# A change to a kernel

A Trainium2 kernel in raw Bass. Each change is traced through the code before it is run; then its result is given, and at the end why.

## The inputs

From the reference program:

~~~python
kernel_name = 'mk_flamingo_gated_d1_seqx_r4_05d586'
~~~

The reference program's inputs, by name, type and shape:

~~~text
x: float32 [16, 128, 256]
ctx_1024: float32 [16, 128, 256]
fside_BxS2_0: float32 [16, 128]
itok_BxS2_0_7: int32 [16, 128]
mask_BxS2_bf0: bool [16, 128]
g_xattn: float32 [1]
g_ffn: float32 [1]
L0_xattn_Wq: float32 [256, 256]
L0_xattn_Wk_b: float32 [8, 256, 256]
L0_xattn_Wv_b: float32 [8, 256, 256]
L0_xattn_Wo: float32 [256, 256]
L0_xattn_bo: float32 [256]
L0_ffn_w_router: float32 [256]
L0_ffn_W_qkv: float32 [768, 256]
L0_ffn_W_out: float32 [256, 256]
L0_ffn_g1: float32 [256]
L0_ffn_g2: float32 [256]
L0_ffn_W1: float32 [682, 256]
L0_ffn_W2: float32 [682, 256]
L0_ffn_W3: float32 [256, 682]
~~~

## The kernel

This version passes the check below. Parts that the changes do not touch are left out, as marked.

~~~python
import numpy as np
import concourse.bass as bass
from concourse import mybir
from contextlib import ExitStack
F32 = mybir.dt.float32
BF16 = mybir.dt.bfloat16
I32 = mybir.dt.int32
U32 = mybir.dt.uint32
U8 = mybir.dt.uint8
ALU = mybir.AluOpType
ACT = mybir.ActivationFunctionType
AX = mybir.AxisListType
P = 128
B = 16
D = 256
KC = D // P
H = 16
HD = D // H
G = 4
C = H // G
SLOT = P // G
E = 8
NTILE = B + E
DFF = 682
FC = 6
DFFP = FC * P
# ... lines 27 to 30 left out
NS = 2
NB = B // NS
UN = 4
TILE_BITS = P.bit_length() - 1
def at_least(eng, sem, n):
    if not (isinstance(n, int) and n == 0):
        eng.wait_ge(sem, n)
def turns(eng, n, body):
    body(0)
    with eng.Fori(1, n) as i:
        body(i)
def build(nc, x, ctx_in, times, times_t, bucket_t, pad, pad_t, g_x, g_f, wq, wkv, wo, bo,
          w_router, wqkv_t, wout_t, g1, g2, w1t, w2t, w3t, out):
    stack = ExitStack()
    with stack:
        def sb(name, shape, dt=F32):
            return stack.enter_context(nc.sbuf_tensor(name, shape, dt))
        def pair(name, shape, dt=F32):
            return [sb(f"{name}{s}", shape, dt) for s in range(NS)]
        def sem(name):
            return stack.enter_context(nc.semaphore(name))
        def sems(name, n=NS):
            return [sem(f"{name}{s}") for s in range(n)]
# ... lines 54 to 60 left out
        neg_half = sb("neg_half", [P, 2])
# ... lines 62 to 74 left out
        wo_pad = sb("wo_pad", [P, C, D])
# ... lines 76 to 79 left out
        wout_pad = sb("wout_pad", [P, C, D])
        w1_pad = sb("w1_pad", [P, KC, DFFP])
        w2_pad = sb("w2_pad", [P, KC, DFFP])
        w3_pad = sb("w3_pad", [P, FC, D])
# ... lines 84 to 107 left out
        expert_f = sb("expert_f", [1, NTILE])
        expert_i = sb("expert_i", [1, NTILE], I32)
        slot_lo_u = sb("slot_lo_u", [P, B], U32)
        slot_hi_u = sb("slot_hi_u", [P, B], U32)
        slot_lo = sb("slot_lo", [P, B])
        slot_hi = sb("slot_hi", [P, B])
        table_cols = sb("table_cols", [P, NTILE], U32)
        tile_index = sb("tile_index", [P, UN], U32)
        x_sb = pair("x_sb", [P, D])
        kv_index = pair("kv_index", [P, 1], U32)
        kv_raw = pair("kv_raw", [P, 2 * D])
        k_pad = pair("k_pad", [P, H, SLOT])
        v1 = pair("v1", [P, H, SLOT])
        v2 = pair("v2", [P, H, SLOT])
        x_bias = pair("x_bias", [P, D])
        stats = pair("stats", [P, 6])
        mean_var = pair("mean_var", [P, 2])
        pow_in = pair("pow_in", [P, 2])
        pow_out = pair("pow_out", [P, 2])
        any_open = pair("any_open", [P, 1])
        q_rstd = pair("q_rstd", [P, 1])
        neg_l = pair("neg_l", [P, P], BF16)
        neg_t = pair("neg_t", [P, P], BF16)
# ... lines 131 to 134 left out
        q_t = pair("q_t", [P, C, P])
        k_t = pair("k_t", [P, C, P])
        q_aug = pair("q_aug", [P, C, P])
        max_pad = pair("max_pad", [P, C, G, SLOT])
        probs = pair("probs", [P, G, C, P])
# ... lines 140 to 142 left out
        attn_t = pair("attn_t", [P, C, P])
# ... lines 144 to 166 left out
        banks = [stack.enter_context(nc.psum_tensor(f"bank{i}", [P, 512], F32)) for i in range(8)]
        def bank(s, g):
            return banks[4 * s + g]
# ... lines 170 to 189 left out
        table_ready = sem("table_ready")
        index_ready = sem("index_ready")
        ctx_gathered = sems("ctx_gathered", UN)
        ctx_turned = sems("ctx_turned", UN)
        ctx_t_ready = sems("ctx_t_ready", UN)
        kv_in_psum = sems("kv_in_psum", UN)
        kv_copied = sems("kv_copied", UN)
        kv_stored = sems("kv_stored", UN)
        x_loaded = sems("x_loaded")
        kv_index_ready = sems("kv_index_ready")
        kv_gathered = sems("kv_gathered")
        k_pad_ready = sems("k_pad_ready")
        v1_ready = sems("v1_ready")
        v2_ready = sems("v2_ready")
        x_bias_ready = sems("x_bias_ready")
        dve_step = sems("dve_step")
        pow_asked = sems("pow_asked")
        pow_ready = sems("pow_ready")
        masks_ready = sems("masks_ready")
        xn_ready = sems("xn_ready")
        xn_in_psum = sems("xn_in_psum")
        xn_t_ready = sems("xn_t_ready")
        q_in_psum = sems("q_in_psum")
        k_in_psum = sems("k_in_psum")
        v_in_psum = sems("v_in_psum")
        q_t_ready = sems("q_t_ready")
        k_t_ready = sems("k_t_ready")
# ... lines 217 to 222 left out
        pv_ready = sems("pv_ready")
# ... lines 224 to 235 left out
        ff_b_ready = sems("ff_b_ready")
# ... lines 237 to 245 left out
        def _(sp):
            sp.dma_start(bucket_i[:, :], bucket_t).then_inc(bucket_loaded, 16)
            sp.dma_start(wkv_sb[:, :, :, :].rearrange("p a e n -> p (a e n)"), wkv).then_inc(wkv_loaded, 16)
            def load_x(s, it):
                sp.dma_start(x_sb[s][:, :], x[bass.ds(NS * it + s, 1), :, :].rearrange("a p d -> (a p) d")
                             ).then_inc(x_loaded[s], 16)
# ... lines 252 to 262 left out
            sp.dma_start(w2_pad[:, :, 0:DFF], w2t.rearrange("(k p) n -> p k n", p=P)).then_inc(weights_loaded, 16)
# ... lines 264 to 266 left out
            sp.dma_start(w3_pad[:, 0:FC - 1, :], w3t[0:(FC - 1) * P, :].rearrange("(k p) n -> p k n", p=P)).then_inc(weights_loaded, 16)
            sp.wait_ge(dve_const, 1)
            for g in range(G):
                for dst, src in ((wo_pad, wo), (wout_pad, wout_t)):
                    sp.dma_start(dst[SLOT * g:SLOT * g + HD, :, :],
                                 src.rearrange("(c g j) n -> g j c n", c=C, g=G)[g]).then_inc(weights_loaded, 16)
            sp.dma_start(w3_pad[0:DFF - (FC - 1) * P, FC - 1, :], w3t[(FC - 1) * P:DFF, :]).then_inc(weights_loaded, 16)
            with sp.Fori(2, NTILE // UN) as i:
                store_tiles(i)
            def half(it, s, has_x, has_z, more):
                if has_z:
                    sp.wait_ge(out_ready[s], it)
                    sp.dma_start(out[bass.ds(NS * (it - 1) + s, 1), :, :].rearrange("a p d -> (a p) d"), y_out[s][:, :]
                                 ).then_inc(out_stored[s], 16)
                if has_x and more:
                    sp.wait_ge(x_bias_ready[s], it + 1)
                    sp.wait_ge(xn_ready[s], it + 1)
                    load_x(s, it + 1)
            def rows(it, first=False, last=False, more=True):
                for s in range(NS):
                    half(it, s, not last, not first, more)
            rows(0, first=True)
            with sp.Fori(1, NB - 1) as it:
                rows(it)
            rows(NB - 1, more=False)
            rows(NB, last=True)
            for s in range(NS):
                sp.wait_ge(out_stored[s], 16 * NB)
# ... lines 295 to 297 left out
        def _(pool):
# ... lines 299 to 303 left out
            pool.affine_select(out=before_b[:, :], in_=before_b[:, :], compare_op=ALU.is_gt, fill=0.0,
                               base=0, pattern=[[1, P]], channel_multiplier=-1)
            pool.affine_select(out=scan_keep[:, :, :], in_=scan_keep[:, :, :], compare_op=ALU.not_equal, fill=0.0,
                               base=0, pattern=[[0, E], [1, B]], channel_multiplier=0).then_inc(routing_consts, 1)
            pool.iota(token_ids_i[:, :], pattern=[[P, B]], base=0, channel_multiplier=1).then_inc(pool_const, 1)
            pool.iota(tile_marks[:, :], pattern=[[P, B]], base=0, channel_multiplier=0,
                      allow_small_or_imprecise_dtypes=True)
            pool.iota(tile_ids[:, :], pattern=[[1, NTILE]], base=0, channel_multiplier=0,
                      allow_small_or_imprecise_dtypes=True)
            pool.iota(places[:, :], pattern=[[1, P]], base=0, channel_multiplier=0,
# ... lines 314 to 320 left out
            pool.memset(neg_half[:, :], -0.5)
            pool.wait_ge(pool_const, 7)
            pool.affine_select(out=ident[:, :], in_=ident[:, :], compare_op=ALU.not_equal, fill=1.0,
                               base=0, pattern=[[-1, P]], channel_multiplier=1).then_inc(pool_const, 1)
            pool.affine_select(out=later_neg[:, :], in_=later_neg[:, :], compare_op=ALU.is_gt, fill=0.0,
                               base=0, pattern=[[1, P]], channel_multiplier=-1)
            pool.affine_select(out=earlier_neg[:, :], in_=earlier_neg[:, :], compare_op=ALU.is_gt, fill=0.0,
                               base=0, pattern=[[-1, P]], channel_multiplier=1)
            for g in range(G):
                ins = pool.affine_select(out=minus_one_rows[:, :], in_=minus_one_rows[:, :], compare_op=ALU.not_equal,
                                         fill=-1.0, base=-(SLOT * g + HD), pattern=[[0, 1]], channel_multiplier=1)
                ins.then_inc(pool_const, 1)
# ... lines 333 to 346 left out
            def hold():
                pool.wait_ge(table_ready, 1)
            def carry(n):
                at_least(pool, pool_carried, n)
                pool.tensor_tensor(pool_held[:, :], neg_half[0:1, 0:1], neg_half[0:1, 0:1], ALU.add).then_inc(pool_carried, 1)
            def gather_tiles(i):
                hold()
                for j in range(UN):
                    at_least(pool, ctx_gathered[j], 16 * i)
                pool.tensor_copy(tile_index[:, :], table_cols[:, bass.ds(UN * i, UN)]).then_inc(index_ready, 1)
                for j in range(UN):
                    pool.wait_ge(index_ready, i + 1)
                    at_least(pool, ctx_turned[j], i)
                    carry(UN * i + j)
                    pool.indirect_dma_start(out=tile_ctx[j][:, :], out_offset=None, in_=ctx_in,
                                            in_offset=bass.IndirectOffsetOnAxis(ap=tile_index[:, j:j + 1], axis=0)
                                            ).then_inc(ctx_gathered[j], 16)
            turns(pool, NTILE // UN, gather_tiles)
            def gather_kv(s, it):
                pool.tensor_copy(kv_index[s][:, :], slot_u[:, bass.ds(NS * it + s, 1)]).then_inc(kv_index_ready[s], 1)
                pool.wait_ge(kv_index_ready[s], it + 1)
                carry(NTILE + NS * it + s)
                pool.indirect_dma_start(out=kv_raw[s][:, :], out_offset=None, in_=kv_sorted,
# ... lines 370 to 375 stand in the diff
                                 ).then_inc(v1_ready[s], 1)
            def add_bias(s, it):
# ... lines 378 to 423 stand in the diff
            act.dma_start(gates_raw[:, 1:2], g_f.rearrange("(a n) -> a n", a=1).to_broadcast([P, 1])).then_inc(small_loaded, 16)
            act.dma_start(g1_col[:, :], g1).then_inc(small_loaded, 16)
            act.dma_start(g2_col[:, :], g2).then_inc(small_loaded, 16)
            act.dma_start(time_cols[:, :], times_t).then_inc(small_loaded, 16)
            act.dma_start(pad_cols[:, :], pad_t).then_inc(small_loaded, 16)
            act.dma_start(router_row[:, :], w_router.rearrange("(a n) -> a n", a=1).to_broadcast([P, D])).then_inc(small_loaded, 16)
            act.dma_start(bias_row[:, :], bo.rearrange("(a n) -> a n", a=1).to_broadcast([P, D])).then_inc(small_loaded, 16)
# ... lines 431 to 437 left out
            turns(act, NTILE // UN, copy_tiles)
            def three(t):
                return t.rearrange("p (k m) -> p k m", k=KC)
            def copy_xn(s, it):
                act.wait_ge(xn_in_psum[s], it + 1)
                act.activation(xn_t[s][:, :, :], three(bank(s, 0)[:, 0:D]), ACT.Copy).then_inc(xn_t_ready[s], 1)
            def copy_q(s, u):
# ... lines 445 to 453 stand in the diff
                act.activation(v2[s][:, :, 0:HD], bank(s, 3)[:, 0:D].rearrange("p (h d) -> p h d", h=H),
                               ACT.Copy).then_inc(v2_ready[s], 1)
            def exponentials(s, u):
                act.wait_ge(scores_t_ready[s], u + 1)
                for g in (3, 0, 1, 2):
                    act.activation(probs[s][:, g, :, :], bank(s, g)[:, :].rearrange("p (c m) -> p c m", c=C),
                                   ACT.Exp, scale=SCALE).then_inc(probs_ready[s], 1)
            def copy_h(s, it):
                act.wait_ge(h_in_psum[s], it + 1)
                act.activation(h_t[s][:, :, :], three(bank(s, 3)[:, 0:D]), ACT.Copy).then_inc(h_t_ready[s], 1)
            def copy_h2(s, it):
                act.wait_ge(h2_in_psum[s], it + 1)
                act.activation(h2_t[s][:, :, :], three(bank(s, 0)[:, 0:D]), ACT.Copy).then_inc(h2_t_ready[s], 1)
            def tanh_half(s, it):
                act.wait_ge(ff_a_ready[s], it + 1)
# ... lines 469 to 506 stand in the diff
            pe.wait_ge(onehot_ready, 1)
            pe.matmul(banks[6][:, 0:P], before_b[:, :], onehot_b[:, :, :], start=True, stop=True)
            pe.matmul(banks[7][:, 0:P], ones_b[:, :], onehot_b[:, :, :], start=True, stop=True).then_inc(counts_ready, 1)
            for b in range(B):
                if b % 4 == 0:
                    pe.wait_ge(places_ready, b // 4 + 1)
                ins = pe.matmul(banks[5][:, 0:NTILE], at_place[:, b, :], id_of_tile[:, b, :], start=(b == 0), stop=(b == B - 1))
            ins.then_inc(table_in_psum, 1)
            def turn(dst, src):
                for k in range(KC):
                    ins = pe.transpose(dst[:, k * P:(k + 1) * P], src[:, k * P:(k + 1) * P], ident[:, :])
                return ins
# ... lines 519 to 521 left out
            def project_tile(j, i):
                expert = nc.tensor.value_load(expert_i[0:1, bass.ds(UN * i + j, 1)], min_val=0, max_val=E - 1)
                pe.wait_ge(ctx_t_ready[j], i + 1)
                at_least(pe, kv_copied[j], i)
                for k in range(KC):
                    ins = pe.matmul(banks[2 + j][:, :], tile_ctx_t[j % 2][:, k, :],
                                    wkv_sb[:, k, bass.ds(expert, 1), :].rearrange("p a n -> p (a n)"),
                                    start=(k == 0), stop=(k == KC - 1))
                ins.then_inc(kv_in_psum[j], 1)
# ... lines 531 to 541 left out
                    project_tile(j, i)
            turns(pe, NTILE // UN, tiles)
            def turn_xn(s, it):
                pe.wait_ge(xn_ready[s], it + 1)
                turn(bank(s, 0), xn[s]).then_inc(xn_in_psum[s], 1)
            def project_pad(dst, w, act_t, chunks=range(C)):
                for c in chunks:
                    for k in range(KC):
# ... lines 550 to 559 stand in the diff
                pe.wait_ge(xn_t_ready[s], it + 1)
                ins = project_pad(bank(s, 1), wq_pad, xn_t[s], chunks)
                if chunks[-1] == C - 1:
                    ins.then_inc(q_in_psum[s], 1)
            def head(t, c, g):
                return t[SLOT * g:SLOT * g + SLOT, c, :]
            def add_mask(s, g, half, mask):
                pe.matmul(bank(s, g)[:, half * 2 * P:(half + 1) * 2 * P].rearrange("p (c m) -> p c m", c=2), ident_b[:, :],
                          mask[:, :].unsqueeze(1).to_broadcast([P, 2, P]), start=True, stop=False, skip_group_check=True)
            def products(s, c, a, b):
                for g in range(G):
                    ins = pe.matmul(bank(s, g)[:, c * P:(c + 1) * P], head(a[s], c, g), head(b[s], c, g),
                                    start=False, stop=True, skip_group_check=True)
                return ins
            def scores_first(s, u, z_count=0):
                pe.wait_ge(masks_ready[s], u + 1)
                pe.wait_ge(q_t_ready[s], u + 1)
                pe.wait_ge(k_t_ready[s], u + 1)
                for g in range(G):
                    if g == G - 1:
                        at_least(pe, x3_ready[s], z_count)
                    add_mask(s, g, 0, neg_l[s])
                for c in (0, 1):
                    products(s, c, q_t, k_t)
                for g in range(G):
                    add_mask(s, g, 1, neg_l[s])
            def scores_chunk(s, c):
                ins = products(s, c, q_t, k_t)
                if c == C - 1:
                    ins.then_inc(scores_ready[s], 1)
            def turn_max(s, u):
                pe.wait_ge(max_ready[s], u + 1)
                for c in range(C):
                    ins = pe.transpose(bank(s, 0)[:, c * P:(c + 1) * P],
                                       max_pad[s][:, c, :, :].rearrange("p g w -> p (g w)"), ident[:, :])
                ins.then_inc(max_in_psum[s], 1)
            def scores_turned_first(s, u):
                for g in (1, 2, 3, 0):
                    if g == 0:
                        pe.wait_ge(q_aug_ready[s], u + 1)
# ... lines 600 to 607 stand in the diff
                    ins.then_inc(scores_t_ready[s], 1)
            def weigh_values(s, u, v):
                pe.wait_ge(probs_ready[s], G * u + G)
                for c in range(C):
                    for g in range(G):
                        ins = pe.matmul(bank(s, 0)[SLOT * g:SLOT * g + SLOT, c * P:(c + 1) * P], v[s][:, G * c + g, :],
                                        probs[s][:, g, c, :], start=True, stop=True)
                ins.then_inc(pv_ready[s], 1)
            def mix_heads(s, u, w):
                pe.wait_ge(attn_t_ready[s], u + 1)
                for c in range(C):
                    ins = pe.matmul(bank(s, 2)[:, 0:D], attn_t[s][:, c, :], w[:, c, :], start=(c == 0), stop=(c == C - 1))
                ins.then_inc(mixed_ready[s], 1)
# ... lines 621 to 626 left out
            def q_and_k_layer2(s, it):
                pe.wait_ge(h_t_ready[s], it + 1)
                project_pad(bank(s, 1), wq2_pad, h_t[s]).then_inc(q_in_psum[s], 1)
                project_pad(bank(s, 2), wk2_pad, h_t[s]).then_inc(k_in_psum[s], 1)
            def v_layer2(s, it):
                for k in range(KC):
                    ins = pe.matmul(bank(s, 3)[:, 0:D], h_t[s][:, k, :], wv2[:, k, :], start=(k == 0), stop=(k == KC - 1))
                ins.then_inc(v_in_psum[s], 1)
# ... lines 635 to 637 left out
            def ff_place(s, n, first, second):
                return (bank(s, first)[:, n * P:(n + 1) * P] if n < 4 else bank(s, second)[:, (n - 4) * P:(n - 3) * P])
            def ff_up(s, w, first, second, chunks, done=None):
                for n in chunks:
                    for k in range(KC):
                        ins = pe.matmul(ff_place(s, n, first, second), w[:, k, n * P:(n + 1) * P], h2_t[s][:, k, :],
                                        start=(k == 0), stop=(k == KC - 1))
                if done is not None:
                    ins.then_inc(done[s], 1)
            def ff_down(s, it, bk, chunks, done=None):
                pe.wait_ge(hidden_ready[s], it + 1)
                for n in chunks:
                    ins = pe.matmul(bk[:, 0:D], hidden[s][:, n * P:(n + 1) * P], w3_pad[:, n, :],
                                    start=(n in (FF_FIRST[0], FF_REST[0])), stop=(n in (FF_FIRST[-1], FF_REST[-1])),
                                    skip_group_check=True)
                if done is not None:
                    ins.then_inc(done[s], 1)
# ... lines 655 to 679 stand in the diff
                if has_x and has_y:
                    q_layer1(s, it, (3,))
                if has_z:
                    ff_down(s, it - 1, bank(s, 3), (0,))
                if has_y:
                    scores_chunk(t, 2)
                if has_z:
                    ff_down(s, it - 1, bank(s, 3), (1,), ff_first_ready)
                if has_y:
                    scores_chunk(t, 3)
                if has_x:
                    scores_first(s, u, it if has_z else 0)
                    if has_y:
                        scores_chunk(s, 2)
                        turn_max(t, v)
                    else:
                        scores_chunk(s, 2)
                    scores_chunk(s, 3)
                elif has_y:
# ... lines 699 to 704 stand in the diff
                if has_y:
                    scores_turned_chunk(t, 3)
                if has_x:
                    scores_turned_first(s, u)
                if has_z:
                    pe.wait_ge(probs_ready[t], G * v + 1)
                    ff_down(s, it - 1, bank(t, 3), (2,))
# ... lines 712 to 726 stand in the diff
                    ff_down(s, it - 1, bank(t, 3), (5,), ff_ready)
                if has_y:
                    pe.wait_ge(h2_t_ready[t], y_it + 1)
                    ff_up(t, w1_pad, 1, 2, range(3))
                if has_x:
                    mix_heads(s, u, wo_pad)
                if has_y:
# ... lines 734 to 754 stand in the diff
        @block.vector
        def _(dve):
            dve.memset(wo_pad[:, :, :], 0.0)
            dve.memset(wout_pad[:, :, :], 0.0)
            dve.memset(w3_pad[:, FC - 1, :], 0.0).then_inc(dve_const, 1)
            dve.wait_ge(bucket_loaded, 16)
            for e in range(E):
                ins = dve.tensor_scalar(onehot[:, e, :], bucket_i[:, :], float(e), None, ALU.is_equal)
            ins.then_inc(route, 1)
# ... lines 764 to 768 left out
            dve.tensor_tensor_scan(totals_scan[:, :, :].rearrange(flat), scan_keep[:, :, :].rearrange(flat),
                                   banks[7][:, 0:P], 0.0, ALU.mult, ALU.add).then_inc(route, 1)
# ... lines 771 to 776 left out
            dve.tensor_tensor(rank[:, :, :].rearrange(flat), rank[:, :, :].rearrange(flat), banks[6][:, 0:P],
                              ALU.add).then_inc(route, 1)
            dve.tensor_reduce(tiles_e[:, :], over[:, :, :], AX.X, ALU.add).then_inc(route, 1)
            dve.wait_ge(route, 6)
            dve.tensor_tensor_scan(tiles_end[:, :], ones_e[:, :], tiles_e[:, :], 0.0, ALU.mult, ALU.add).then_inc(route, 1)
# ... lines 782 to 786 left out
            dve.scalar_tensor_tensor(rank[:, :, :], tiles_base[:, :].unsqueeze(2).to_broadcast([P, E, B]), float(P),
                                     rank[:, :, :], ALU.mult, ALU.add).then_inc(route, 1)
            dve.tensor_reduce(expert_f[:, :], past[:, :, :], AX.X, ALU.add).then_inc(route, 1)
# ... lines 790 to 793 left out
            dve.tensor_reduce(slot_f[:, :], rank[:, :, :].rearrange("p e b -> p b e"), AX.X, ALU.add).then_inc(route, 1)
# ... lines 795 to 815 left out
            for t in (w1_pad, w2_pad):
                ins = dve.memset(t[:, :, DFF:DFFP], 0.0)
            ins.then_inc(dve_const, 1)
            dve.wait_ge(dve_const, 2)
            def copy_tiles(i):
                for j in range(UN):
                    dve.wait_ge(kv_in_psum[j], i + 1)
                    at_least(dve, kv_stored[j], 16 * i)
# ... lines 824 to 826 left out
            dve.wait_ge(weights_loaded, 16 * (6 + 2 * G))
# ... lines 828 to 832 left out
            for k in range(KC):
# ... lines 834 to 836 left out
                dve.tensor_scalar(wv2[:, k, :], raw_qkv[:, k, 2 * D:3 * D], g1_col[:, k:k + 1], None, ALU.mult)
                dve.tensor_scalar(w1_pad[:, k, 0:DFF], w1_pad[:, k, 0:DFF], g2_col[:, k:k + 1], None, ALU.mult)
                dve.tensor_scalar(w2_pad[:, k, 0:DFF], w2_pad[:, k, 0:DFF], g2_col[:, k:k + 1], None, ALU.mult)
            dve.wait_ge(rows_loaded, 32)
            dve.tensor_scalar(open_rows[:, :], pad_rows[:, :], -NEG, NEG, ALU.mult, ALU.add)
            dve.tensor_scalar(open_cols[:, :], pad_cols[:, :], -NEG, NEG, ALU.mult, ALU.add)
            dve.wait_ge(gates_ready, 1)
            dve.tensor_scalar(bias_row[:, :], bias_row[:, :], gates[:, 0:1], None, ALU.mult).then_inc(weights_ready, 1)
# ... lines 845 to 852 stand in the diff
                ins.then_inc(dve_step[s], 1)
            def last_step(s):
                dve.wait_ge(dve_step[s], base[s] + count[s])
            def moments(s, src):
                step(s, dve.bn_stats(stats[s][:, :], src))
                last_step(s)
                dve.memset(dve_held[:, :], 0.0)
                step(s, dve.bn_aggr(mean_var[s][:, :], stats[s][:, :]))
                last_step(s)
                step(s, dve.tensor_scalar(pow_in[s][:, 0:1], mean_var[s][:, 1:2], LN_EPS, None, ALU.add))
                last_step(s)
                dve.scalar_tensor_tensor(pow_in[s][:, 1:2], pow_in[s][:, 0:1], RMS_EPS, mean_var[s][:, 1:2],
                                         ALU.mult, ALU.add).then_inc(pow_asked[s], 1)
            def time_masks(s, it):
                b = NS * it + s
                t_row = time_rows[:, bass.ds(b * P, P)]
                t_col = time_cols[:, bass.ds(b, 1)]
                step(s, dve.scalar_tensor_tensor(neg_l[s][:, :], t_row, t_col, open_rows[:, bass.ds(b * P, P)],
                                                 ALU.is_le, ALU.mult))
                dve.tensor_scalar(neg_t[s][:, :], t_row, t_col, open_cols[:, bass.ds(b, 1)], ALU.is_ge, ALU.mult
                                  ).then_inc(masks_ready[s], 1)
                last_step(s)
                step(s, dve.tensor_reduce(any_open[s][:, :], neg_l[s][:, :], AX.X, ALU.max))
            def normalise_x(s, it):
                dve.wait_ge(pow_ready[s], 3 * it + 1)
                last_step(s)
                step(s, dve.scalar_tensor_tensor(q_rstd[s][:, :], any_open[s][:, :], 0.0, pow_out[s][:, 0:1],
                                                 ALU.is_equal, ALU.mult))
                last_step(s)
                dve.tensor_scalar(xn[s][:, :], x_sb[s][:, :], mean_var[s][:, 0:1], q_rstd[s][:, 0:1],
                                  ALU.subtract, ALU.mult).then_inc(xn_ready[s], 1)
            def maxima(s, u):
                dve.wait_ge(scores_ready[s], u + 1)
                for g in range(G):
                    ins = dve.tensor_reduce(max_pad[s][:, :, g, HD], bank(s, g)[:, :].rearrange("p (c m) -> p c m", c=C),
                                            AX.X, ALU.max)
                ins.then_inc(max_ready[s], 1)
            def join_max(s, u):
                dve.wait_ge(max_in_psum[s], u + 1)
                dve.tensor_tensor(q_aug[s][:, :, :], bank(s, 0)[:, :].rearrange("p (c m) -> p c m", c=C), q_t[s][:, :, :],
                                  ALU.add).then_inc(q_aug_ready[s], 1)
            def divide(s, u):
                dve.wait_ge(pv_ready[s], u + 1)
# ... lines 896 to 904 left out
            def residual1(s, it):
                dve.wait_ge(mixed_ready[s], 2 * it + 1)
                dve.wait_ge(x_bias_ready[s], it + 1)
                at_least(dve, out_ready[s], it)
                step(s, dve.scalar_tensor_tensor(x1[s][:, :], bank(s, 2)[:, 0:D], gates[:, 0:1], x_bias[s][:, :],
                                                 ALU.mult, ALU.add))
                last_step(s)
                dve.memset(dve_held[:, :], 0.0).then_inc(x1_ready[s], 1)
            def normalise_x1(s, it):
# ... lines 914 to 919 left out
                step(s, dve.tensor_tensor_reduce(junk[s][:, :], y[s][:, :], router_row[:, :], 1.0, 0.0, ALU.mult,
                                                 ALU.add, score[s][:, 0:1]))
                last_step(s)
                dve.tensor_copy(score_wide[s][:, :], score[s][:, 0:1].to_broadcast([P, P])).then_inc(score_ready[s], 1)
            def rank_masks(s, it):
# ... lines 925 to 934 left out
                dve.tensor_tensor(neg_t[s][:, :], mask_a[s][:, :], mask_b[s][:, :], ALU.min).then_inc(masks_ready[s], 1)
            def residual2(s, it):
                dve.wait_ge(mixed_ready[s], 2 * it + 2)
                step(s, dve.tensor_tensor(x2[s][:, :], bank(s, 2)[:, 0:D], y[s][:, :], ALU.add))
                last_step(s)
                step(s, dve.tensor_tensor_reduce(junk[s][:, :], x2[s][:, :], x2[s][:, :], 1.0 / D, 0.0, ALU.mult,
                                                 ALU.add, score[s][:, 0:1]))
                last_step(s)
                dve.tensor_scalar(pow_in[s][:, :], score[s][:, 0:1].to_broadcast([P, 2]), RMS_EPS, None, ALU.add
# ... lines 944 to 947 left out
            def swiglu(s, it):
                dve.wait_ge(tanh_ready[s], it + 1)
                dve.scalar_tensor_tensor(silu_a[s][:, 0:512], tanh_a[s][:, 0:512], 1.0, bank(s, 1)[:, :], ALU.add, ALU.mult)
                step(s, dve.scalar_tensor_tensor(silu_a[s][:, 512:DFFP], tanh_a[s][:, 512:DFFP], 1.0,
                                                 bank(s, 2)[:, 0:DFFP - 512], ALU.add, ALU.mult))
                dve.wait_ge(ff_b_ready[s], it + 1)
# ... lines 954 to 957 left out
            def residual3_first(s, it):
                dve.wait_ge(ff_first_ready[s], it + 1)
                dve.tensor_tensor(x3[s][:, :], bank(s, 3)[:, 0:D], x2[s][:, :], ALU.add).then_inc(x3_ready[s], 1)
            def residual3(s, it):
                dve.wait_ge(ff_ready[s], it + 1)
                dve.wait_ge(x3_ready[s], it + 1)
                step(s, dve.tensor_tensor(x4[s][:, :], bank(1 - s, 3)[:, 0:D], x3[s][:, :], ALU.add))
                at_least(dve, out_stored[s], 16 * it)
                last_step(s)
                dve.scalar_tensor_tensor(y_out[s][:, :], x4[s][:, :], gates[:, 1:2], x1[s][:, :], ALU.mult, ALU.add
# ... lines 968 to 983 stand in the diff
                    residual3_first(s, it - 1)
                if has_y:
                    maxima(t, 2 * y_it + 1)
                    join_max(t, 2 * y_it + 1)
                if has_x:
                    maxima(s, 2 * it)
# ... lines 990 to 1019 stand in the diff
_ORDER = ["x", "ctx", "times", "times_t", "bucket_t", "pad", "pad_t", "g_x", "g_f", "wq", "wkv", "wo", "bo",
          "w_router", "wqkv_t", "wout_t", "g1", "g2", "w1t", "w2t", "w3t"]
def kernel(x, ctx_1024, fside_BxS2_0, itok_BxS2_0_7, mask_BxS2_bf0, g_xattn, g_ffn, L0_xattn_Wq, L0_xattn_Wk_b,
           L0_xattn_Wv_b, L0_xattn_Wo, L0_xattn_bo, L0_ffn_w_router, L0_ffn_W_qkv, L0_ffn_W_out, L0_ffn_g1,
           L0_ffn_g2, L0_ffn_W1, L0_ffn_W2, L0_ffn_W3):
    import concourse.bacc as bacc
    from concourse.bass_utils import run_bass_kernel_spmd
    lay = lambda a: np.ascontiguousarray(a)
# ... lines 1028 to 1049 left out
~~~

## The check

Each version is built for the chip and then run in the instruction-level simulator with its race detector on. The run must end, and the outputs must be finite and agree with the reference within bounds. A version can fail by a data race, a semaphore race, a deadlock, NaN or inf, wrong values, a read of memory that it has not written, or a refusal by the build. The simulator fills memory that was never written with NaN and refuses most reads of bytes that still belong to an earlier tile. The race detector takes semaphore waits and drains, with what follows from them, as order. Queue order serves between TensorE's matmuls and transposes, except in the row-tile case below; on another engine it does not order a compute instruction's write after an earlier compute instruction's read, whatever the distance. It also counts as data races, when nothing orders them, two engines on one PSUM bank and 32-partition quadrant, reads included; two matmuls from different row tiles of one tiling mode into one bank and quadrant; and two Pool instructions in which different Q7 cores both read or both write the same 16 partitions, the cores being counted from each operand's start partition. A wait on an engine's compute instruction covers its earlier compute instructions. Most reads of SBUF or PSUM bytes last written under another tensor's name are refused, padding included.

## Change 1, to the kernel above

~~~diff
--- before.py
+++ after.py
@@ -370,6 +370,10 @@
                                         in_offset=bass.IndirectOffsetOnAxis(ap=kv_index[s][:, 0:1], axis=0)
                                         ).then_inc(kv_gathered[s], 16)
             def spread_kv(s, it):
+                hold()
+                pool.wait_ge(kv_gathered[s], 16 * it + 16)
+                at_least(pool, k_in_psum[s], 2 * it)
+                at_least(pool, pv_ready[s], 2 * it)
                 pool.tensor_copy(k_pad[s][:, :, 0:HD], kv_raw[s][:, 0:D].rearrange("p (h d) -> p h d", h=H)
                                  ).then_inc(k_pad_ready[s], 1)
                 pool.tensor_copy(v1[s][:, :, 0:HD], kv_raw[s][:, D:2 * D].rearrange("p (h d) -> p h d", h=H)
@@ -378,46 +382,48 @@
                 pool.wait_ge(x_loaded[s], 16 * it + 16)
                 at_least(pool, x1_ready[s], it)
                 pool.tensor_tensor(x_bias[s][:, :], x_sb[s][:, :], bias_row[:, :], ALU.add).then_inc(x_bias_ready[s], 1)
-            def power(s, it, k, first=False):
+            def power(s, it, k):
                 if k == 0:
                     at_least(pool, h2_ready[s], it)
                 pool.wait_ge(pow_asked[s], 3 * it + k + 1)
-                if k == 0 and not first:
-                    pool.wait_ge(kv_gathered[s], 16 * it + 16)
-                    at_least(pool, k_in_psum[s], 2 * it)
-                    at_least(pool, pv_ready[s], 2 * it)
                 pool.tensor_tensor(pow_out[s][:, :], pow_in[s][:, :], neg_half[:, :], ALU.pow).then_inc(pow_ready[s], 1)
-            power(0, 0, 0, first=True)
+            def keys_and_values(s, it, more):
+                spread_kv(s, it)
+                if more:
+                    hold()
+                    pool.wait_ge(v1_ready[s], it + 1)
+                    gather_kv(s, it + 1)
+            power(0, 0, 0)
             hold()
             for j in range(UN):
                 pool.wait_ge(kv_stored[j], 16 * (NTILE // UN))
             for s in range(NS):
                 gather_kv(s, 0)
             pool.wait_ge(weights_ready, 1)
-            pool.wait_ge(kv_gathered[0], 16)
-            def half(it, s, has_x, y_it, more):
-                if has_x:
-                    if s > 0 or y_it is not None:
-                        power(s, it, 0)
-                    spread_kv(s, it)
-                    add_bias(s, it)
-                    if more:
-                        hold()
-                        pool.wait_ge(v1_ready[s], it + 1)
-                        gather_kv(s, it + 1)
+            keys_and_values(0, 0, True)
+            add_bias(0, 0)
+            def half(it, s, has_x, y_it, f_it, more):
+                t = 1 - s
+                if f_it is not None:
+                    keys_and_values(t, f_it, more)
                 if y_it is not None:
-                    power(1 - s, y_it, 2)
+                    power(t, y_it, 2)
+                if f_it is not None:
+                    power(t, f_it, 0)
                 if has_x:
                     power(s, it, 1)
-            def rows(it, first=False, last=False, more=True):
-                half(it, 0, not last, None if first else it - 1, more)
-                if not last:
-                    half(it, 1, True, it, more)
+                if f_it is not None:
+                    add_bias(t, f_it)
+            def rows(it, first=False, left=2):
+                half(it, 0, left >= 0, None if first else it - 1, it if left >= 0 else None, left >= 1)
+                if left >= 0:
+                    half(it, 1, True, it, it + 1 if left >= 1 else None, left >= 2)
             rows(0, first=True)
-            with pool.Fori(1, NB - 1) as it:
+            with pool.Fori(1, NB - 2) as it:
                 rows(it)
-            rows(NB - 1, more=False)
-            rows(NB, last=True)
+            rows(NB - 2, left=1)
+            rows(NB - 1, left=0)
+            rows(NB, left=-1)
         @block.scalar
         def _(act):
             act.dma_start(gates_raw[:, 0:1], g_x.rearrange("(a n) -> a n", a=1).to_broadcast([P, 1])).then_inc(small_loaded, 16)
@@ -445,9 +451,9 @@
                 act.wait_ge(q_in_psum[s], u + 1)
                 act.activation(q_t[s][:, :, :], bank(s, 1)[:, :].rearrange("p (c m) -> p c m", c=C),
                                ACT.Copy).then_inc(q_t_ready[s], 1)
-            def copy_k(s, u):
+            def copy_k(s, u, src):
                 act.wait_ge(k_in_psum[s], u + 1)
-                act.activation(k_t[s][:, :, :], bank(s, 2)[:, :].rearrange("p (c m) -> p c m", c=C),
+                act.activation(k_t[s][:, :, :], src[:, :].rearrange("p (c m) -> p c m", c=C),
                                ACT.Identity, bias=minus_one_rows[:, 0:1]).then_inc(k_t_ready[s], 1)
             def copy_v(s, it):
                 act.wait_ge(v_in_psum[s], it + 1)
@@ -469,38 +475,38 @@
                 act.activation(tanh_a[s][:, 0:512], bank(s, 1)[:, :], ACT.Tanh, scale=0.5)
                 act.activation(tanh_a[s][:, 512:DFFP], bank(s, 2)[:, 0:DFFP - 512], ACT.Tanh, scale=0.5
                                ).then_inc(tanh_ready[s], 1)
-            def half(it, s, has_x, y_it):
+            def half(it, s, has_x, y_it, f_it):
                 t = 1 - s
                 if y_it is not None:
                     copy_q(t, 2 * y_it + 1)
-                    copy_k(t, 2 * y_it + 1)
+                    copy_k(t, 2 * y_it + 1, bank(t, 2))
                 if has_x:
                     copy_xn(s, it)
                 if y_it is not None:
                     copy_v(t, y_it)
-                if has_x and y_it is not None:
-                    copy_k(s, 2 * it)
+                if has_x:
                     copy_q(s, 2 * it)
-                elif has_x:
-                    copy_q(s, 2 * it)
-                    copy_k(s, 2 * it)
                 if y_it is not None:
                     exponentials(t, 2 * y_it + 1)
                 if has_x:
                     exponentials(s, 2 * it)
+                if f_it is not None:
+                    copy_k(t, 2 * f_it, bank(s, 1))
                 if y_it is not None:
                     copy_h2(t, y_it)
                     tanh_half(t, y_it)
                 if has_x:
                     copy_h(s, it)
-            def rows(it, first=False, last=False):
-                half(it, 0, not last, None if first else it - 1)
-                if not last:
-                    half(it, 1, True, it)
+            def rows(it, first=False, left=1):
+                half(it, 0, left >= 0, None if first else it - 1, it if left >= 0 else None)
+                if left >= 0:
+                    half(it, 1, True, it, it + 1 if left >= 1 else None)
+            copy_k(0, 0, bank(1, 1))
             rows(0, first=True)
-            with act.Fori(1, NB) as it:
+            with act.Fori(1, NB - 1) as it:
                 rows(it)
-            rows(NB, last=True)
+            rows(NB - 1, left=0)
+            rows(NB, left=-1)
         @block.tensor
         def _(pe):
             pe.wait_ge(routing_consts, 1)
@@ -550,10 +556,10 @@
                         ins = pe.matmul(dst[:, c * P:(c + 1) * P], w[:, k, c * P:(c + 1) * P], act_t[:, k, :],
                                         start=(k == 0), stop=(k == KC - 1))
                 return ins
-            def turn_k(s, it):
+            def turn_k(s, it, dst):
                 pe.wait_ge(k_pad_ready[s], it + 1)
                 for c in range(C):
-                    ins = pe.transpose(bank(s, 2)[:, c * P:(c + 1) * P],
+                    ins = pe.transpose(dst[:, c * P:(c + 1) * P],
                                        k_pad[s][:, G * c:G * c + G, :].rearrange("p g w -> p (g w)"), ident[:, :])
                 ins.then_inc(k_in_psum[s], 1)
             def q_layer1(s, it, chunks):
@@ -600,8 +606,11 @@
                     add_mask(s, g, 0, neg_t[s])
                 for c in (0, 1):
                     products(s, c, k_t, q_aug)
+            def scores_turned_second(s):
                 for g in range(G):
                     add_mask(s, g, 1, neg_t[s])
+                for c in (2, 3):
+                    scores_turned_chunk(s, c)
             def scores_turned_chunk(s, c):
                 ins = products(s, c, k_t, q_aug)
                 if c == C - 1:
@@ -655,25 +664,24 @@
             pe.wait_ge(weights_ready, 1)
             pe.wait_ge(pads_ready, 2 * NS)
             FF_FIRST, FF_REST = (0, 1), (2, 3, 4, 5)
-            def half(it, s, has_x, y_it, has_z):
+            def half(it, s, has_x, y_it, has_z, f_it):
                 t = 1 - s
                 has_y = y_it is not None
                 u, v = 2 * it, (2 * y_it + 1 if has_y else None)
+                if has_y and has_x:
+                    pe.wait_ge(k_t_ready[s], u + 1)
                 if has_y:
                     q_and_k_layer2(t, y_it)
                 if has_z:
                     pe.wait_ge(hidden_ready[s], it)
                 if has_x:
                     turn_xn(s, it)
-                    if has_y:
-                        turn_k(s, it)
                 if has_y:
                     v_layer2(t, y_it)
                 if has_x and has_y:
                     q_layer1(s, it, (0, 1, 2))
                 elif has_x:
                     q_layer1(s, it, (0, 1, 2, 3))
-                    turn_k(s, it)
                 if has_y:
                     pe.wait_ge(v2_ready[t], y_it + 1)
                     scores_first(t, v)
@@ -699,6 +707,8 @@
                     turn_max(t, v)
                 if has_y:
                     scores_turned_first(t, v)
+                    for g in range(G):
+                        add_mask(t, g, 1, neg_t[t])
                     scores_turned_chunk(t, 2)
                 if has_x:
                     turn_max(s, u)
@@ -712,15 +722,18 @@
                 if has_y:
                     weigh_values(t, v, v2)
                 if has_x:
-                    scores_turned_chunk(s, 2)
-                    scores_turned_chunk(s, 3)
+                    scores_turned_second(s)
+                if has_z:
+                    ff_down(s, it - 1, bank(t, 3), (3,))
                 if has_y:
                     mix_heads(t, v, wout_pad)
                 if has_z:
-                    ff_down(s, it - 1, bank(t, 3), (3, 4))
+                    ff_down(s, it - 1, bank(t, 3), (4,))
                 if has_x:
                     pe.wait_ge(v1_ready[s], it + 1)
                     weigh_values(s, u, v1)
+                if f_it is not None:
+                    turn_k(t, f_it, bank(s, 1))
                 if has_y:
                     turn_h2(t, y_it)
                 if has_z:
@@ -734,21 +747,23 @@
                     ff_up(t, w1_pad, 1, 2, range(3, FC), ff_a_ready)
                     if has_z:
                         pe.wait_ge(out_ready[s], it)
-                    ff_up(t, w2_pad, 3, 0, range(5))
+                    ff_up(t, w2_pad, 3, 0, range(4))
                 if has_x:
                     turn_h(s, it)
                 if has_y:
-                    ff_up(t, w2_pad, 3, 0, range(5, FC), ff_b_ready)
+                    ff_up(t, w2_pad, 3, 0, range(4, FC), ff_b_ready)
                 if has_x:
                     turn_score(s, it)
-            def rows(it, first=False, last=False):
-                half(it, 0, not last, None if first else it - 1, not first)
-                if not last:
-                    half(it, 1, True, it, not first)
+            def rows(it, first=False, left=1):
+                half(it, 0, left >= 0, None if first else it - 1, not first, it if left >= 0 else None)
+                if left >= 0:
+                    half(it, 1, True, it, not first, it + 1 if left >= 1 else None)
+            turn_k(0, 0, bank(1, 1))
             rows(0, first=True)
-            with pe.Fori(1, NB) as it:
+            with pe.Fori(1, NB - 1) as it:
                 rows(it)
-            rows(NB, last=True)
+            rows(NB - 1, left=0)
+            rows(NB, left=-1)
             ff_down(1, NB - 1, bank(1, 3), FF_FIRST, ff_first_ready)
             pe.wait_ge(x3_ready[0], NB)
             ff_down(1, NB - 1, bank(0, 3), FF_REST, ff_ready)
@@ -845,8 +860,8 @@
             dve.wait_ge(weights_ready, 1)
             with dve.Fori(3, NTILE // UN) as i:
                 copy_tiles(i)
-            X_STEPS, Y_STEPS, Z_STEPS = 15, 8, 2
-            ROW_STEPS = X_STEPS + Y_STEPS + Z_STEPS
+            F_STEPS, X_STEPS, Y_STEPS, Z_STEPS = 6, 9, 8, 2
+            ROW_STEPS = F_STEPS + X_STEPS + Y_STEPS + Z_STEPS
             base, count = [0] * NS, [0] * NS
             def step(s, ins):
                 count[s] += 1
@@ -968,16 +983,11 @@
                                          ).then_inc(out_ready[s], 1)
             dve.wait_ge(consts_ready, 1)
             dve.wait_ge(pads_ready, 2 * NS)
-            def half(it, s, has_x, y_it, has_z):
+            def half(it, s, has_x, y_it, has_z, f_it):
                 t = 1 - s
-                has_y = y_it is not None
+                has_y, has_f = y_it is not None, f_it is not None
                 if has_z:
                     swiglu(s, it - 1)
-                if has_x:
-                    dve.wait_ge(x_loaded[s], 16 * it + 16)
-                    moments(s, x_sb[s][:, :])
-                    time_masks(s, it)
-                    normalise_x(s, it)
                 if has_y:
                     rank_masks(t, y_it)
                 if has_z:
@@ -990,30 +1000,43 @@
                     join_max(s, 2 * it)
                 if has_y:
                     divide(t, 2 * y_it + 1)
-                if has_y:
                     residual2(t, y_it)
+                if has_f:
+                    time_masks(t, f_it)
+                if has_y:
                     normalise_x2(t, y_it)
                 if has_x:
                     divide(s, 2 * it)
                 if has_z:
                     residual3(s, it - 1)
+                if has_f:
+                    dve.wait_ge(x_loaded[t], 16 * f_it + 16)
+                    moments(t, x_sb[t][:, :])
                 if has_x:
                     residual1(s, it)
                     moments(s, x1[s][:, :])
+                if has_f:
+                    normalise_x(t, f_it)
+                if has_x:
                     normalise_x1(s, it)
-            def rows(it, first=False, last=False):
-                count[:] = [0, 0]
+            def rows(it, first=False, left=1):
                 if not first:
-                    base[0], base[1] = ROW_STEPS * it - Z_STEPS, ROW_STEPS * it - Y_STEPS - Z_STEPS
-                half(it, 0, not last, None if first else it - 1, not first)
-                if not last:
-                    half(it, 1, True, it, not first)
-                    assert count[0] == ROW_STEPS - Z_STEPS * first, count
-                    assert count[1] == (X_STEPS if first else ROW_STEPS), count
+                    base[0], base[1] = ROW_STEPS * it - Z_STEPS + F_STEPS, ROW_STEPS * it - Y_STEPS - Z_STEPS
+                    count[:] = [0, 0]
+                half(it, 0, left >= 0, None if first else it - 1, not first, it if left >= 0 else None)
+                if left >= 0:
+                    half(it, 1, True, it, not first, it + 1 if left >= 1 else None)
+                    assert count[0] == ROW_STEPS + first * (F_STEPS - Z_STEPS) - (left < 1) * F_STEPS, count
+                    assert count[1] == (F_STEPS + X_STEPS if first else ROW_STEPS), count
+            time_masks(0, 0)
+            dve.wait_ge(x_loaded[0], 16)
+            moments(0, x_sb[0][:, :])
+            normalise_x(0, 0)
             rows(0, first=True)
-            with dve.Fori(1, NB) as it:
+            with dve.Fori(1, NB - 1) as it:
                 rows(it)
-            rows(NB, last=True)
+            rows(NB - 1, left=0)
+            rows(NB, left=-1)
             swiglu(1, NB - 1)
             residual3_first(1, NB - 1)
             residual3(1, NB - 1)
~~~

### Trace

Step 1. Hunks in order.
- Pool `spread_kv`: takes in the waits on `kv_gathered`, `k_in_psum`, `pv_ready`. `power` loses them.
- Pool schedule: new `keys_and_values`; `half` gains `f_it`, the row whose keys, norm and bias are prepared for the other stream t one half early; the loop becomes `Fori(1, NB - 2)` with two peeled rows and a final one.
- ACT: `copy_k` takes a source bank; layer 1's copy moves after `exponentials`, reading `bank(s, 1)`.
- PE: `turn_k` takes a destination, `bank(s, 1)`, and moves after `weigh_values(s, u, v1)`; `scores_turned_second` is split out; `ff_down` and `ff_up` chunks are regrouped; new wait on `k_t_ready[s]`.
- DVE: step constants split into `F_STEPS, X_STEPS, Y_STEPS, Z_STEPS = 6, 9, 8, 2`; time masks, x moments and `normalise_x` move to the earlier half; `base` and `count` formulas change.

Step 2. Pool counts. Is `carry(NTILE + NS * it + s)` still met in sequence? The first gathers are (0,0) and (1,0), n = 24 and 25. `keys_and_values(0, 0, True)` gathers (0,1), n = 26. half(0,0) gathers (1,1), 27; half(0,1) gathers (0,2), 28. With NB = 8, row 6 (left=1) gathers (1,7) and nothing for stream 0, whose row 7 was gathered in row 5. No gap. `pool.wait_ge(v1_ready[s], it + 1)` orders the next gather after both reads of `kv_raw`.

Step 3. WAR on `k_pad` and `v1`. `at_least(pool, pv_ready[s], 2 * it)` waits for the layer-2 weighing of row f-1, which is later on PE than that row's `turn_k` and its v1 weighing. Closed by that line.

Step 4. `turn_k(t, f_it, bank(s, 1))`: is the bank free? `weigh_values(s, u, v1)` first waits `probs_ready[s] >= G*u + G`, so all four exponentials have read their banks. ACT then reads it in `copy_k(t, 2 * f_it, bank(s, 1))`. The next writer is `q_and_k_layer2` in the following half, behind `pe.wait_ge(k_t_ready[s], u + 1)`, where s is the old t. The initial use of `bank(1, 1)` = banks[5] follows `k_pad_ready[0]`, which stands behind the Pool waits on all `kv_stored`; the store-side lines are left out.

Step 5. Does `copy_k(t, 2 * f_it, ...)` overwrite `k_t[t]` under PE reads? It waits for `k_in_psum[t]`, raised by a transpose behind the layer-2 `scores_turned_chunk(t, 3)` on PE. Ordered. The count runs 2f+1 from `turn_k` and 2f+2 from layer 2, in PE order.

Step 6. Score split. `add_mask(s, g, 1, ...)` has start=True, which the Trainium skill's PSUM page says clears bits over the whole bank and quadrants. Chunks 0 and 1 are finished by then, so nothing later accumulates onto them. `ff_down` (3,) and (4,) accumulate in `bank(t, 3)`; between them `mix_heads` writes `bank(t, 2)`. No bits are lost.

Step 7. DVE early masks. `time_masks(t, f_it)` writes `neg_l[t]`, `neg_t[t]` after `residual2(t, y_it)`, which waits `mixed_ready[t] >= 2*y_it + 2`; PE's mask reads come before that `mix_heads`. `xn[t]` is covered by the same wait. `pow_in[t]` is rewritten after `normalise_x2`, whose printed partner on Pool is `power(t, y_it, 2)`; its own lines are left out. Requests run k2(t), k0(t), k1(s) on DVE, matching Pool's order.

Step 8. x loads: half(1,0) needs x of stream 1, row 1. SP issues it in row 0 after `x_bias_ready[1] >= 1` and `xn_ready[1] >= 1`, both produced in half(0,0). half(1,1) needs stream 0, row 2: SP row 1 waits `out_ready[0] >= 1`, from half(1,0). No cycle.

Step 9. DVE step counts. `last_step` waits `base[s] + count[s]` on `dve_step[s]`. Does `base` equal what has really been incremented?
The steps of F are: `time_masks` 2, `moments` 3, `normalise_x` 1, total 6.
Stream 0: prologue 6. Row 0 adds X 9, Y 8 and F(0,1) 6, so 29. `base[0]` at it=1 is 25*1 - 2 + 6 = 29. Agrees.
Middle row 4: 29 + 3*25 = 104; formula 100 - 2 + 6 = 104. Agrees.
Row 7 start: 29 + 6*25 = 179; formula 175 + 4 = 179. Agrees.
Stream 1: row 0 gives F 6 + X 9 = 15; formula 25 - 8 - 2 = 15. At it=8: 15 + 7*25 = 190; formula 200 - 10 = 190. Agrees.

Step 10. The last row for stream 0. Row NB-1 = 7 is called with left=0, so `it + 1 if left >= 1 else None` gives f_it=None in half(7,1): F(0,8) does not run. The assert knows this: `- (left < 1) * F_STEPS`, giving count[0] = 19. So the semaphore stands at 179 + 19 = 198 after row 7.
`rows(NB, left=-1)` still executes `base[0], base[1] = ROW_STEPS * it - Z_STEPS + F_STEPS, ...` with it=8: 200 - 2 + 6 = 204, and count is reset to 0. The formula contains the F that was skipped: 6 too many.
In that row half(8,0) has z for s=0: `swiglu(0, 7)` makes a step, and `residual3(0, 7)` makes one and then calls `last_step(0)`.

Step 11. Can the wait be met some other way? In `residual3`, with count 2, the target is 204 + 2 = 206; the semaphore can reach only 198 + 2 = 200. `dve_step[0]` is raised only by `step` on DVE itself, which is standing at that wait. Any `last_step(0)` in the left-out part of `swiglu` would stop even earlier, at 205 against 199. The asserts sit under `if left >= 0`, so the build does not notice. `out_ready[0]` then never reaches 8, SP waits on it before storing the last row of stream 0, and PE's tail waits too.

Step 12. Weighing. The bank moves, Pool counts and mask reuse close on printed waits. The stranded wait at row NB is fixed by arithmetic on every schedule; no earlier fault was found in rows 0 to 7. The forecast is a hang on DVE in the final row, for stream 0.

Verdict before the run: it deadlocks (chance of passing: 3 in 100).

### Result

The version deadlocked.

~~~text
DeadlockException: Deadlock detected!
simulate(): machine quiescent with 34 timeline(s) still parked — deadlock:
  core 0 I-195: parked on SemWait { wait: SyncWait { sync_type: semaphore, id: 234, ant_name: Some("out_ready0"), wait_mode: sem_ge_imm, wait_value: Some(8), wait_reg: None }, receive_overhead_ns: 0 }
  core 0 I-2508: parked on SemWait { wait: SyncWait { sync_type: semaphore, id: 226, ant_name: Some("hidden_ready0"), wait_mode: sem_ge_imm, wait_value: Some(8), wait_reg: None }, receive_overhead_ns: 29 }
  core 0 I-3489: parked on SemWait { wait: SyncWait { sync_type: semaphore, id: 160, ant_name: Some("dve_step0"), wait_mode: sem_ge_imm, wait_value: Some(205), wait_reg: None }, receive_overhead_ns: 7 }
[cut]
~~~

## Trying a fix

Steps 10 and 11 found it: the message's `dve_step0` wait for 205 is `base[0]` 204 plus one step, likely in `swiglu`'s left-out lines, against 199 reached. The waits for 8 on `hidden_ready0` and `out_ready0` follow from it. The message is cut.

~~~diff
--- before.py
+++ after.py
@@ -1022,5 +1022,5 @@
             def rows(it, first=False, left=1):
                 if not first:
-                    base[0], base[1] = ROW_STEPS * it - Z_STEPS + F_STEPS, ROW_STEPS * it - Y_STEPS - Z_STEPS
+                    base[0], base[1] = ROW_STEPS * it - Z_STEPS + (left >= 0) * F_STEPS, ROW_STEPS * it - Y_STEPS - Z_STEPS
                     count[:] = [0, 0]
                 half(it, 0, left >= 0, None if first else it - 1, not first, it if left >= 0 else None)
~~~

With `left=-1` the base for stream 0 becomes 200 - 2 = 198, the count that row 7 leaves, so the waits are for 199 and 200, as reached. Other rows keep their bases, and stream 1 stays at 190. No wait is lost that was met rightly. The remaining risk is a race hidden until now, in left-out lines or in the tail after row 8; the early masks and banks looked ordered, so a pass is likely. Chance of passing: 85 in 100.

The patched version passed the check.

The run confirms that the final row now ends with all its step waits met. The patch cures the fault: the base equals the increments made, it adds no order, and it gives up no part of the change. The place inside `swiglu` remains an inference about left-out lines. The asserts still do not cover the call with `left=-1`. The patched version was not run on a chip.

## Why change 1 failed

The rule comes from the code: `last_step(s)` is met only if `base[s] + count[s]` is no more than the increments made on `dve_step[s]`, and DVE, which makes them through `step`, cannot make more while it stands at that wait.

Before the change all X steps of a row ran in that row, so `ROW_STEPS * it - Z_STEPS` was also right for the final call. On a chip the same count could not be reached either (not run).

The trace in hindsight. Step 10 decided it, and step 11 gave both possible stops; the message shows the earlier one, not the 206 in `residual3`. In row NB no printed `last_step(0)` comes before that second step, which bears out a wait in the left-out part of `swiglu`. The recounts of step 9 (29, 104, 179; 15, 190) hold. Steps 4 and 7 rested partly on left-out lines: the store of the tiles and the body of `normalise_x2`. Step 12 therefore claimed too much in saying that the bank moves close on printed waits. The patched version keeps the moved `turn_k`, the early masks and the Pool schedule and passed, so those closings agree with a run in the simulator.

To carry over. When a software pipeline shifts work into an earlier iteration, recount every compile-time semaphore base for the drain call, where the shifted work is skipped, and see whether the build's assertions cover that call.
